# A change to a kernel

A Trainium2 kernel in raw Bass. Each change is traced through the code before it is run; then its result is given, and at the end why.

## The inputs

From the reference program:

~~~python
kernel_name = 'mk_adj_resnorm_d2_adj_r2_372e08'
_drawn_inputs = setup_inputs
def setup_inputs(seed: int=0):
    np.random.seed(seed)
    _w = jnp.asarray
    def _rec_inputs():
        import jax
        import jax.numpy as jnp
        _gk = jax.random.key(seed)
        x = -0.0004776 + 1.001 * jax.random.normal(jax.random.fold_in(_gk, 1), (1354, 512), jnp.float32)
        _a = jax.random.bernoulli(jax.random.fold_in(_gk, 2), 0.0118168, (1354, 1354))
        _a = jnp.logical_or(_a, jnp.eye(1354, dtype=bool))
        _af = _a.astype(jnp.float32)
        adj = _af
        return (x, adj)
    x, adj = _rec_inputs()
    def _L0_gnn_setup():
        import jax, jax.numpy as jnp
        import numpy as np
        N, H, E, HEADS = (1500, 512, 10000, 8)
        DK = H // HEADS
        key = jax.random.key(seed)
        k1, k2, k3, k4 = jax.random.split(key, 4)
        inst_feature = jax.random.normal(k1, (N, H), dtype=jnp.float32)
        rel_pair_index = jax.random.randint(k2, (E, 2), 0, N, dtype=jnp.int64)
        agg = jnp.zeros((N, N), dtype=jnp.float32)
        agg = agg.at[rel_pair_index[:, 0], rel_pair_index[:, 1]].set(1.0)
        agg = agg.at[jnp.arange(N), jnp.arange(N)].set(1.0)
        std = float(np.sqrt(2.0 / (H + DK)))
        Wq = jax.random.normal(k3, (H, H), dtype=jnp.float32) * std
        Wk = jax.random.normal(k4, (H, H), dtype=jnp.float32) * std
        bq = jnp.zeros((H,), dtype=jnp.float32)
        bk = jnp.zeros((H,), dtype=jnp.float32)
        return {'inst_feature': inst_feature, 'aggregator_matrix': agg, 'rel_pair_index': rel_pair_index, 'Wq': Wq, 'bq': bq, 'Wk': Wk, 'bk': bk}
    _L0_gnn_all = _L0_gnn_setup()
    _L0_gnn_in = {k: v for k, v in _L0_gnn_all.items() if k in ('rel_pair_index', 'Wq', 'bq', 'Wk', 'bk')}
    del _L0_gnn_all
    def _L1_gnn_setup():
        import jax, jax.numpy as jnp
        import numpy as np
        N = 4096
        D = 512
        def adjacent_mat(adj):
            adj = adj + jnp.eye(adj.shape[0], dtype=adj.dtype)
            deg = jnp.sum(adj, axis=1)
            dinv = jnp.where(deg > 0, deg ** (-0.5), 0.0).astype(adj.dtype)
            return dinv[:, None] * adj * dinv[None, :]
        key = jax.random.key(seed)
        k1, k2 = jax.random.split(key)
        x = jax.random.normal(k1, (N, D), dtype=jnp.float32)
        Coefficient2 = 1e-08 * jnp.ones((N, N), dtype=jnp.float32)
        A = jax.random.uniform(k2, (N, N), dtype=jnp.float32)
        return {'x': x, 'Coefficient2': Coefficient2, 'A': A}
    _L1_gnn_all = _L1_gnn_setup()
    _L1_gnn_in = {k: v for k, v in _L1_gnn_all.items() if k in ()}
    del _L1_gnn_all
    return {'x': x, 'adj': adj, 'L0_gnn_rel_pair_index': _L0_gnn_in['rel_pair_index'], 'L0_gnn_Wq': _L0_gnn_in['Wq'], 'L0_gnn_bq': _L0_gnn_in['bq'], 'L0_gnn_Wk': _L0_gnn_in['Wk'], 'L0_gnn_bk': _L0_gnn_in['bk']}
def setup_inputs(seed=0):
    import zlib
    import numpy as np
    out = dict(_drawn_inputs(seed))
    spreads = {'L0_gnn_bq': (0.0, 0.8), 'L0_gnn_bk': (0.0, 0.8)}
    factors = {'L0_gnn_Wq': 4.81, 'L0_gnn_Wk': 4.595}
    for name, (base, spread) in spreads.items():
        noise = np.random.default_rng([zlib.crc32(name.encode()), seed]).standard_normal(out[name].shape)
        drawn = base * np.exp(spread * noise) if base else spread * noise
        out[name] = jnp.asarray(drawn.astype(out[name].dtype))
    for name, factor in factors.items():
        out[name] = (out[name] * factor).astype(out[name].dtype)
    return out
~~~

## The kernel

This version passes the check below. Parts that the changes do not touch are left out, as marked.

~~~python
import concourse.bass as bass
from concourse import mybir
from concourse.alu_op_type import AluOpType as ALU
from contextlib import ExitStack
import numpy as np
ACT = mybir.ActivationFunctionType
AX = mybir.AxisListType
f32, bf16, f16, i32 = mybir.dt.float32, mybir.dt.bfloat16, mybir.dt.float16, mybir.dt.int32
P = 128
N, H = 1354, 512
HEADS = 8
DK = H // HEADS
E = 10000
C = -(-N // P)
NP = C * P
TAIL = N - (C - 1) * P
EC = -(-E // P)
EFULL = E // EC
EREST = E - EFULL * EC
HC = H // P
STAGES = 3
DIAG = 1e-7
EPS = 1e-5
E_ZERO = float(np.exp(-DIAG))
FAR = 1e30
XS, ZS = 2048.0, 64.0
EXPONENT = 0x7F800000
TOP = 127 + 14 + 127
GROUP_A = list(range(0, 6))
GROUP_B = list(range(6, C))
X_LOADS = [(0, 3), (3, 7), (7, C)]
BLOCK = 16
ECP = -(-EC // BLOCK) * BLOCK
HU = H + 3
PARTS = [(0, 6), (6, 9), (9, C)]
AHEAD = list(range(0, 5))
BESIDE = list(range(5, C))
BEFORE_LOOP1B, IN_LOOP2, IN_LOOP3, IN_LOOP4 = 1, 2, 1, 1
ROWS_V = (1, 3, 5)
ROWS_S = tuple(r for r in range(C) if r not in ROWS_V)
SUB, OBJ, USED, SUB1, KEY = range(5)
EX_S, EX_0, EX_D, EX_ONE, EX_FIRST, EX_N = 0, HEADS, 2 * HEADS, 3 * HEADS, 3 * HEADS + 1, 3 * HEADS + 2
class Steps:
    def __init__(self, eng, sem, base=0, by=1):
        self.eng, self.sem, self.base, self.by, self.n = eng, sem, base, by, 0
    def __call__(self, instruction):
        instruction.then_inc(self.sem, self.by)
        self.n += self.by
        self.eng.wait_ge(self.sem, self.base + self.n)
PACK_STEPS, SCORE_STEPS, LOOP2_STEPS, ROW_STEPS, LOOP3_STEPS, SUM_STEPS = 5, 3, 12, 12, 17, 3
LOOP4_STEPS, TOTAL_STEPS = 18, 2
def build(nc, x, adj, adj_t, pairs, wq_t, bq, wk_t, bk, out):
    ctx = ExitStack()
    with ctx:
        ctx.enter_context(nc.allow_non_contiguous_dma(reason="the adjacency's diagonal"))
        def sb(name, shape, dt):
            return ctx.enter_context(nc.sbuf_tensor(name, shape, dt))
        def sem(name):
            return ctx.enter_context(nc.semaphore(name))
        at = sb("at", [P, C, NP], f16)
        bm = sb("bm", [P, C, NP], f16)
        xs = sb("xs", [P, C, H], f32)
        u = sb("u", [P, C, HU], f32)
        terms = sb("terms", [P, 2, C, H], f16)
        work = sb("work", [P, ECP * P], f16)
        stage = sb("stage", [P, STAGES * NP], f32)
        gath = sb("gath", [P, 2, H], f32)
        gath_u = sb("gath_u", [P, HU], f32)
        gath_t = sb("gath_t", [P, 2, HC, P], f32)
        biases = sb("biases", [1, 2, H], f32)
# ... lines 71 to 80 left out
        row_x = words[:, 18 * P + 3 * H:18 * P + 4 * H]
        row_x0 = words[:, 18 * P + 4 * H:18 * P + 5 * H]
        stg = stage[:, :].rearrange("p (s n) -> p s n", s=STAGES)
        w_sb = stage[:, 0:2 * HC * H].rearrange("p (w c n) -> p w c n", w=2, c=HC)
        pair_rows = stage[:, 0:2 * N].rearrange("p (w n) -> p w n", w=2)
        bm_e = stage[:, 2 * N:2 * N + NP // 2].bitcast(f16)
        node_row = stage[:, 2 * N + NP // 2:2 * N + NP].bitcast(f16)
        ident = sb("ident", [P, P], f32)
        ident16 = sb("ident16", [P, P], f16)
        ones = sb("ones", [P, P], f32)
        ones16 = sb("ones16", [P, P], f16)
        above16 = sb("above16", [P, P], f16)
        slot_row = sb("slot_row", [P, P], f16)
        slot_id = sb("slot_id", [P, EC], f32)
        raw = sb("raw", [P, EC, 2], i32)
        pf = sb("pf", [P, EC, 2], f32)
        pg = sb("pg", [P, EC, 2], f32)
        ok = sb("ok", [P, EC], f32)
        ok2 = sb("ok2", [P, EC], f32)
        at_idx = sb("at_idx", [P, EC], i32)
        kept = sb("kept", [P, EC], f32)
        code = sb("code", [P, EC, 3], f16)
        rank = sb("rank", [P, EC], f32)
        onecol = sb("onecol", [P, EC], f32)
        total16 = sb("total16", [P, 1], f16)
        base = sb("base", [P, 2], f32)
        count_i = sb("count_i", [P, 2], i32)
        tiles_i = sb("tiles_i", [P, 1], i32)
        slots = sb("slots", [P, EC, 5], f32)
        scores = sb("scores", [P, EC, HEADS], f32)
        exps = sb("exps", [P, EC, EX_N], f32)
        so = sb("so", [P, 5], f32)
        so_i = sb("so_i", [P, 2], i32)
        other = sb("other", [P, 2], f32)
        ahead = sb("ahead", [P, 1], f32)
        earlier = sb("earlier", [P, 4], f32)
        slot_col = sb("slot_col", [P, P], f32)
        same = sb("same", [P, P], f32)
        same_row = sb("same_row", [P, P], f32)
        same_key = sb("same_key", [P, P], f32)
        s8 = sb("s8", [P, HEADS], f32)
        s_other = sb("s_other", [P, HEADS], f32)
        m8 = sb("m8", [P, HEADS], f32)
        m_new = sb("m_new", [P, HEADS], f32)
        ex = sb("ex", [P, EX_N], f32)
        ex_other = sb("ex_other", [P, EX_N], f32)
        z_sum = sb("z_sum", [P, EX_N], f32)
        zz = sb("zz", [P, HEADS], f32)
        shares = sb("shares", [P, 3, HEADS], f32)
        wcd = sb("wcd", [P, 3], f32)
        coef = sb("coef", [P, 5], f32)
        change = sb("change", [P, EC, 1], f32)
        spot = sb("spot", [P, 3], f32)
        spot_i = sb("spot_i", [P, 1], i32)
        one_z = sb("one_z", [P, C], f32)
        ratio = sb("ratio", [P, C], f32)
        a_ii = sb("a_ii", [P, C], f32)
        row_a = sb("row_a", [P, C], f32)
        col_a = sb("col_a", [P, C], f32)
        squares = sb("squares", [P, 2, C], f32)
        roots = sb("roots", [P, 2, C], f32)
        inverse = sb("inverse", [P, 2, C], f32)
        dinv_x = sb("dinv_x", [P, C], f32)
        dinv_z = sb("dinv_z", [P, C], f32)
        peak = sb("peak", [P, 5], f32)
        peak_i = sb("peak_i", [1, 4], i32)
        scale = sb("scale", [P, 2], f32)
        stats = sb("stats", [P, C, 6], f32)
# ... lines 149 to 154 left out
        ps = ctx.enter_context(nc.psum_tensor("ps", [P, 8, 512], f32))
        u_rows = nc.dram_tensor("u_rows", [N, HU], f32).ap()
        x1_rows = nc.dram_tensor("x1_rows", [N + P, H], f32).ap()
        v_rows = nc.dram_tensor("v_rows", [EC * P, H], f32).ap()
# ... lines 159 to 168 left out
        pool_step = sem("pool_step")
        pool_passed = sem("pool_passed")
        idx_ready = sem("idx_ready")
        kept_in = sem("kept_in")
# ... lines 173 to 192 left out
        u_stored = sem("u_stored")
        nodes_ready = sem("nodes_ready")
        x1_stored = sem("x1_stored")
        l1_step = sem("l1_step")
        score_step = sem("score_step")
        l1_onehot = sem("l1_onehot")
        l1_packed = sem("l1_packed")
        l1_slots = sem("l1_slots")
        idx_taken = sem("idx_taken")
        l1_sub = sem("l1_sub")
        l1_obj = sem("l1_obj")
# ... lines 204 to 238 left out
        l4_x1 = sem("l4_x1")
        l4_x0 = sem("l4_x0")
        l4_bm = sem("l4_bm")
        l4_dz = sem("l4_dz")
        l4_done = sem("l4_done")
# ... lines 244 to 268 left out
        x_rows = x[0:(C - 1) * P, :].rearrange("(c p) d -> p c d", p=P)
        adj_flat = adj_t.rearrange("a b -> (a b)").rearrange("(n o) -> n o", o=1)
        def ax_bank(i):
            return i if i < 8 else i - 3
        def rows_cast(eng, r):
            if r in ROWS_V:
                eng.wait_ge(rows_v, ROWS_V.index(r) + 1)
            else:
                eng.wait_ge(rows_s, ROWS_S.index(r) + 1)
        def loop_tiles(eng):
            eng.wait_ge(tiles_ready, 1)
            return eng.value_load(tiles_i[0:1, 0:1], min_val=1, max_val=EC)
        block = ctx.enter_context(nc.Block())
        @block.sync
        def _(sp):
# ... lines 284 to 292 left out
            for k in range(C):
# ... lines 294 to 296 left out
                rows = P if k < C - 1 else TAIL
                sp.dma_start(stg[0:rows, k % STAGES, 0:N], adj_t[k * P:k * P + rows, :]).then_inc(stage_in[k % STAGES], 16)
            sp.dma_start(a_ii[:, 0:C - 1].rearrange("p (c o) -> p c o", o=1), bass.AP(tensor=adj_t.tensor, offset=0, ap=[[N + 1, P], [P * (N + 1), C - 1], [1, 1]])).then_inc(aii_in, 16)
            sp.dma_start(a_ii[0:TAIL, C - 1:C],
                         bass.AP(tensor=adj_t.tensor, offset=(C - 1) * P * (N + 1), ap=[[N + 1, TAIL], [1, 1]])).then_inc(aii_in, 16)
            sp.dma_start(biases[0:1, 0, :], bq.rearrange("(o n) -> o n", o=1)).then_inc(bias_in, 16)
            sp.dma_start(biases[0:1, 1, :], bk.rearrange("(o n) -> o n", o=1)).then_inc(bias_in, 16)
            for r in range(C):
# ... lines 305 to 310 left out
                rows = P if r < C - 1 else TAIL
                sp.dma_start(stg[0:rows, n % STAGES, 0:N], adj[r * P:r * P + rows, :]).then_inc(stage_in[n % STAGES], 16)
            sp.wait_ge(rows_s, len(ROWS_S))
            sp.wait_ge(rows_v, len(ROWS_V))
            sp.dma_start(w_sb[:, 0, :, :], wq_t.rearrange("(c p) n -> p c n", p=P)).then_inc(w_in, 16)
            sp.dma_start(w_sb[:, 1, :, :], wk_t.rearrange("(c p) n -> p c n", p=P)).then_inc(w_in, 16)
            for m, (lo, hi) in enumerate(PARTS):
# ... lines 318 to 321 left out
                for i in range(lo, hi):
                    rows = P if i < C - 1 else TAIL
                    sp.wait_ge(x1_ready, i + 1)
                    sp.dma_start(x1_rows[i * P:i * P + rows, :], xs[0:rows, i, :]).then_inc(x1_stored, 16)
            tiles = loop_tiles(sp)
            sp.wait_ge(x1_fixed, tiles * 16)
            sp.sem_inc(s_passed, 1)
            sp.wait_ge(xt_lo, C)
            for i in range(C):
                rows = P if i < C - 1 else TAIL
                sp.dma_start(xs[0:rows, i, :], x1_rows[i * P:i * P + rows, :]).then_inc(x1_in, 16)
            for i in range(C):
                rows = P if i < C - 1 else TAIL
                sp.wait_ge(scaled, i + 1)
                sp.dma_start(out[i * P:i * P + rows, :], xs[0:rows, i, :]).then_inc(out_done, 16)
            sp.wait_ge(out_done, 16 * C)
        @block.gpsimd
        def _(pool):
            step = Steps(pool, pool_step)
            for t in (ident, ident16, above16):
                v = 1.0 if t is above16 else 0.0
                pool.memset(t[:, :], v).then_inc(pool_step, 1)
                step.n += 1
            pool.wait_ge(pool_step, step.n)
            for t in (ident, ident16):
                pool.affine_select(out=t[:, :], in_=t[:, :], compare_op=ALU.not_equal, fill=1.0, base=0,
                                   pattern=[[-1, P]], channel_multiplier=1).then_inc(consts, 1)
            pool.affine_select(out=above16[:, :], in_=above16[:, :], compare_op=ALU.is_gt, fill=0.0, base=0,
                               pattern=[[1, P]], channel_multiplier=-1).then_inc(consts, 1)
            imp = dict(allow_small_or_imprecise_dtypes=True)
            pool.iota(slot_row[:, :], pattern=[[1, P]], base=1, channel_multiplier=0, **imp).then_inc(consts, 1)
            pool.iota(slot_id[:, :], pattern=[[P, EC]], base=0, channel_multiplier=1, **imp).then_inc(consts, 1)
            pool.iota(slot_col[:, :], pattern=[[1, P]], base=0, channel_multiplier=0, **imp).then_inc(consts, 1)
            pool.wait_ge(idx_ready, 1)
            for c in range(EC):
                pool.indirect_dma_start(out=kept[:, c:c + 1], out_offset=None, in_=adj_flat,
                                        in_offset=bass.IndirectOffsetOnAxis(ap=at_idx[:, c:c + 1], axis=0)).then_inc(kept_in, 16)
            def pool_wait(signal, value):
                pool.wait_ge(signal, value)
                pool.sem_inc(pool_passed, 1)
            tiles = loop_tiles(pool)
            def take_indices(t, n):
                pool.tensor_copy(so_i[:, :], slots[:, bass.ds(t, 1), 0:2].rearrange("p o f -> p (o f)")).then_inc(idx_taken, 1)
                pool_wait(idx_taken, n)
            def gather_x(w, done):
                pool.indirect_dma_start(out=gath[:, w, :], out_offset=None, in_=x,
                                        in_offset=bass.IndirectOffsetOnAxis(ap=so_i[:, w:w + 1], axis=0)).then_inc(done, 16)
            with pool.Fori(0, tiles) as t:
                pool_wait(l1_slots, t + 1)
                take_indices(t, t + 1)
                gather_x(1, l1_obj)
                gather_x(0, l1_sub)
                pool_wait(l1_tile, t + 2)
            pool.wait_ge(u_stored, 16 * C)
            pool.sem_inc(pool_passed, 1)
            with pool.Fori(0, tiles) as t:
                take_indices(t, tiles + t + 1)
                pool.indirect_dma_start(out=gath_u[:, :], out_offset=None, in_=u_rows,
                                        in_offset=bass.IndirectOffsetOnAxis(ap=so_i[:, 0:1], axis=0)).then_inc(l3_u, 16)
                gather_x(1, l3_obj)
                gather_x(0, l3_sub)
                pool_wait(l3_tile, t + 1)
                pool.dma_start(v_rows[bass.ts(t, P), :], prod).then_inc(v_stored, 16)
                pool_wait(v_stored, t * 16 + 16)
                pool.sem_inc(prod_free, 1)
            pool.iota(node_row, pattern=[[1, NP]], base=0, channel_multiplier=0, **imp).then_inc(nodes_ready, 1)
            pool.wait_ge(x1_stored, 16 * C)
            pool.sem_inc(pool_passed, 1)
            with pool.Fori(0, tiles) as t:
                pool_wait(l4_tile, t + 1)
                take_indices(t, tiles * 2 + t + 1)
                pool.indirect_dma_start(out=row_x0, out_offset=None, in_=x1_rows[0:N, :],
                                        in_offset=bass.IndirectOffsetOnAxis(ap=so_i[:, 0:1], axis=0)).then_inc(l4_x0, 16)
                for w, matrix in ((0, adj), (1, adj_t)):
                    pool.indirect_dma_start(out=pair_rows[:, w, :], out_offset=None, in_=matrix,
                                            in_offset=bass.IndirectOffsetOnAxis(ap=so_i[:, 0:1], axis=0)).then_inc(l4_bm, 16)
                with pool.Fori(0, tiles) as o:
                    pool.dma_start(v_other, v_rows[bass.ts(o, P), :]).then_inc(l4_v, 16)
                    pool_wait(l4_sum, t * tiles + o + 1)
                pool_wait(l4_x0, t * 16 + 16)
                pool_wait(l4_x1, t + 1)
                pool.indirect_dma_start(out=x1_rows, out_offset=bass.IndirectOffsetOnAxis(ap=spot_i[:, 0:1], axis=0),
                                        in_=row_x, in_offset=None).then_inc(x1_fixed, 16)
                pool_wait(x1_fixed, t * 16 + 16)
                pool.sem_inc(row_free, 1)
        @block.scalar
        def _(act):
            act.wait_ge(scale_ready, 1)
            for k in range(C):
                act.activation(terms[:, 0, k, :], xs[:, k, :], ACT.Copy, scale=scale[:, 0:1]).then_inc(x_hi, 1)
                if k % 2 == 0:
                    act.wait_ge(stage_in[k % STAGES], 16 * (k // STAGES + 1))
                    rows = P if k < C - 1 else TAIL
                    if k == C - 1:
                        act.wait_ge(pads, 11)
                    act.activation(at[0:rows, k, 0:N], stg[0:rows, k % STAGES, 0:N], ACT.Copy,
                                   accum_out=col_a[0:rows, k:k + 1]).then_inc(at_even, 1)
            def ax_evacuate(i, bank):
                act.wait_ge(ax_done, i + 1)
                act.activation(u[:, i, 0:H], ps[:, bank, :], ACT.Copy, scale=scale[:, 1:2]).then_inc(ax_out, 1)
            def adj_rows(r):
                n = C + r
                rows = P if r < C - 1 else TAIL
                act.wait_ge(stage_in[n % STAGES], 16 * (n // STAGES + 1))
                act.activation(bm[0:rows, r, 0:N], stg[0:rows, n % STAGES, 0:N], ACT.Copy,
                               accum_out=row_a[0:rows, r:r + 1]).then_inc(rows_s, 1)
            for r in (0, 2, 4):
                adj_rows(r)
            for i in GROUP_A:
                ax_evacuate(i, i)
            def roots_of(m):
                lo, hi = PARTS[m]
                act.wait_ge(var0, m + 1)
                act.activation(roots[:, :, lo:hi], squares[:, :, lo:hi], ACT.Sqrt).then_inc(std0, 1)
            def dense_norm(m):
                act.wait_ge(nmr_ready, m + 1)
                for i in range(*PARTS[m]):
                    act.activation(xs[:, i, :], xs[:, i, :], ACT.Identity, scale=inverse[:, 0, i:i + 1],
                                   bias=nmr[:, i:i + 1]).then_inc(x1_ready, 1)
            def high_terms(m):
                act.wait_ge(x1_ready, PARTS[m][1])
                for i in range(*PARTS[m]):
                    act.activation(terms[:, 0, i, :], xs[:, i, :], ACT.Copy, scale=dinv_x[:, i:i + 1]).then_inc(xt_hi, 1)
# ... lines 445 to 463 left out
            def bx_evacuate(i):
                act.wait_ge(bx_done, i + 1)
                act.activation(u[:, i, 0:H], ps[:, i % 5, :], ACT.Copy).then_inc(bx_out, 1)
# ... lines 467 to 482 left out
            act.activation(warm[:, :], warm[:, :], ACT.Sqrt).then_inc(warmed, 1)
            for i in BESIDE[:-IN_LOOP4]:
                bx_evacuate(i)
            with act.Fori(0, tiles) as t:
                act.wait_ge(l4_var, t + 1)
                act.activation(coef[:, 4:5], coef[:, 3:4], ACT.Sqrt, bias=eps_c[:, 0:1]).then_inc(l4_root, 1)
                with act.If(t < 1):
                    for i in BESIDE[-IN_LOOP4:]:
                        bx_evacuate(i)
            for i in range(C):
# ... lines 493 to 498 left out
        def _(pe):
            def together_step(k, first, last, bank_free, ready, matrix, done, chunks=GROUP_A):
                ready(k)
                for i in chunks:
                    if first:
                        bank_free(i)
                    for s in range(2):
                        m = pe.matmul(ps[:, i, :], matrix[:, k, i * P:(i + 1) * P], terms[:, s, k, :],
                                      start=first and s == 0, stop=last and s == 1)
                    if last:
                        m.then_inc(done, 1)
            def in_turn(first, last, bank_free, bank_of, matrix, done):
                def one_chunk(i):
                    bank_free(i)
                    for k in range(C):
                        for s in range(2):
                            m = pe.matmul(ps[:, bass.ds(bank_of(i), 1), :].rearrange("p o d -> p (o d)"),
                                          matrix[:, k, bass.ts(i, P)], terms[:, s, k, :],
                                          start=(k == 0 and s == 0), stop=(k == C - 1 and s == 1))
                    m.then_inc(done, 1)
                if last - first == 1:
                    one_chunk(first)
                else:
                    with pe.Fori(first, last) as i:
                        one_chunk(i)
            pe.wait_ge(consts, 6)
            pe.wait_ge(peak_found, 1)
            pe.transpose(ps[0:1, 7, 0:P], peak[:, 0:1], ident[:, :]).then_inc(peak_row, 1)
            pe.wait_ge(pads, 11)
            pe.wait_ge(scale_found, 1)
            pe.matmul(ps[:, 7, P:P + 2], ones[0:1, :], peak_i[0:1, 2:4].bitcast(f32), start=True, stop=True).then_inc(scale_row, 1)
            for k in range(C):
                pe.wait_ge(at_odd if k % 2 else at_even, k // 2 + 1)
                together_step(k, k == 0, k == C - 1, lambda i: None, lambda k: pe.wait_ge(x_lo, k + 1), at, ax_done)
            in_turn(6, 8, lambda i: None, lambda i: i, at, ax_done)
            in_turn(8, C, lambda i: pe.wait_ge(ax_out, i - 2), lambda i: i - 3, at, ax_done)
            pe.wait_ge(ax_out, 5)
            def bx_step(k):
                together_step(k, k == 0, k == C - 1, lambda i: None, lambda k: pe.wait_ge(xt_lo, k + 1), bm, bx_done, AHEAD)
            def bx_chunks(first, n):
                for i in BESIDE[first:first + n]:
                    in_turn(i, i + 1, lambda i: pe.wait_ge(bx_out, i - 4), lambda i: i % 5, bm, bx_done)
            for k in range(0, 7):
                pe.wait_ge(bm_ready, k + 1)
                bx_step(k)
            pe.wait_ge(base_in, 1)
            pe.wait_ge(ax_out, C)
            pe.matmul(ps[:, 5, 0:1], above16[:, :], total16[:, :], start=True, stop=True)
            pe.matmul(ps[:, 5, 1:2], ones16[:, :], total16[:, :], start=True, stop=True).then_inc(base_done, 1)
            pe.wait_ge(bm_ready, C)
            for k in range(7, C):
                bx_step(k)
            tiles = loop_tiles(pe)
            with pe.Fori(0, tiles) as t:
                for c in range(EC):
                    if c % BLOCK == 0:
                        pe.wait_ge(l1_onehot, t * (ECP // BLOCK) + c // BLOCK + 1)
                    m = pe.matmul(ps[:, 7, 0:3], onehot[:, c // BLOCK, :, c % BLOCK], code[:, c, :], start=(c == 0), stop=(c == EC - 1))
                m.then_inc(l1_packed, 1)
            pe.wait_ge(w_in, 32)
            pe.wait_ge(bias_in, 32)
            bx_chunks(0, BEFORE_LOOP1B)
            with pe.Fori(0, tiles) as t:
                pe.wait_ge(l1_tile, t + 1)
                for w, got in ((1, l1_obj), (0, l1_sub)):
                    pe.wait_ge(got, 16 * t + 16)
                    for c in range(HC):
                        m = pe.transpose(ps[:, 5 if w else 7, c * P:(c + 1) * P], gath[:, w, c * P:(c + 1) * P], ident[:, :])
                    m.then_inc(l1_turned, 1)
                for n, (w, done) in enumerate(((1, l1_k), (0, l1_q))):
                    pe.matmul(ps[:, 5 + w, :], ones[0:1, :], biases[0:1, w, :], start=True, stop=False)
                    pe.wait_ge(l1_turned_sb, 2 * t + 1 + n)
                    for c in range(HC):
                        m = pe.matmul(ps[:, 5 + w, :], gath_t[:, w, c, :], w_sb[:, w, c, :], start=False, stop=(c == HC - 1))
                    m.then_inc(done, 1)
            with pe.Fori(0, tiles) as t:
                with pe.Fori(0, tiles) as o:
                    pe.wait_ge(id_diag, t * tiles + o + 1)
                    pe.matmul(ps[:, 7, 0:2 * P], ones[:, :], words[:, 8 * P:10 * P], start=True, stop=True).then_inc(id_row, 1)
                    pe.wait_ge(s_diag, t * tiles + o + 1)
                    for g in range(2):
                        m = pe.matmul(ps[:, 5 + g, :], ones[:, :], words[:, g * 512:(g + 1) * 512], start=True, stop=True)
                    m.then_inc(s_row, 1)
                with pe.If(t < 1):
                    bx_chunks(BEFORE_LOOP1B, IN_LOOP2)
            with pe.Fori(0, tiles) as t:
                pe.wait_ge(l3_diag, t + 1)
                pe.matmul(ps[:, 7, 0:P], ones[:, :], diag[:, 8, :], start=True, stop=True).then_inc(l3_row, 1)
                with pe.Fori(0, tiles) as o:
                    pe.wait_ge(l3_same, t * tiles + o + 1)
                    pe.matmul(ps[:, 6, 0:EX_N], same[:, :], ex_other[:, :], start=True, stop=True).then_inc(l3_sum, 1)
                with pe.If(t < 1):
                    bx_chunks(BEFORE_LOOP1B + IN_LOOP2, IN_LOOP3)
            placed = BEFORE_LOOP1B + IN_LOOP2 + IN_LOOP3
            bx_chunks(placed, len(BESIDE) - placed - IN_LOOP4)
            def change_product(c, done, added, before):
                if c >= 2:
                    pe.wait_ge(added, before + c - 1)
                for s in range(2):
                    m = pe.matmul(ps[:, 6 + c % 2, :], bm_e[:, c * P:(c + 1) * P], dz[:, s, :], start=(s == 0), stop=(s == 1))
                m.then_inc(done, 1)
            with pe.Fori(0, tiles) as t:
                with pe.If(t > 0):
                    pe.wait_ge(l4_dz, t + 1)
                    for c in range(C):
                        change_product(c, l4_done, l4_added, t * C)
                pe.wait_ge(l4_diag, t + 1)
                pe.matmul(ps[:, 7, 0:P], ones[:, :], diag[:, 8, :], start=True, stop=True).then_inc(l4_row, 1)
                with pe.Fori(0, tiles) as o:
                    pe.wait_ge(l4_v, (t * tiles + o) * 16 + 16)
                    pe.wait_ge(l4_same, t * tiles + o + 1)
                    pe.matmul(ps[:, 6, :], same[:, :], v_other, start=True, stop=True).then_inc(l4_sum, 1)
                with pe.If(t < 1):
                    bx_chunks(len(BESIDE) - IN_LOOP4, IN_LOOP4)
            pe.wait_ge(l4_dz, tiles + 1)
            change_product(0, last_done, last_added, 0)
            change_product(1, last_done, last_added, 0)
            pe.wait_ge(bx_out, C)
            for k in range(C):
                if k + 2 < C:
                    change_product(k + 2, last_done, last_added, 0)
                together_step(k, k == 0, k == C - 1, lambda i: None, lambda k: pe.wait_ge(zt_lo, k + 1), at, y_done)
            pe.wait_ge(last_added, C)
            in_turn(6, 8, lambda i: None, lambda i: i, at, y_done)
            in_turn(8, C, lambda i: pe.wait_ge(y_added, i - 7), lambda i: i - 8, at, y_done)
        @block.vector
        def _(dve):
# ... lines 626 to 632 left out
            dve.memset(at[:, C - 1, :], 0.0).then_inc(pads, 1)
            dve.memset(at[:, 0:C - 1, N:NP], 0.0).then_inc(pads, 1)
            dve.memset(bm[:, C - 1, :], 0.0).then_inc(pads, 1)
            dve.memset(bm[:, 0:C - 1, N:NP], 0.0).then_inc(pads, 1)
            dve.memset(ones[:, :], 1.0).then_inc(pads, 1)
            dve.sem_inc(prod_free, 1)
            dve.sem_inc(row_free, 1)
            dve.sem_inc(l1_tile, 1)
            dve.sem_inc(l4_dz, 1)
            dve.sem_inc(l4_done, C)
            dve.sem_inc(l4_added, C)
            main(dve.memset(ones16[:, :], 1.0))
            main(dve.memset(onecol[:, :], 1.0))
# ... lines 646 to 668 left out
            main(dve.tensor_reduce(peak[0:1, 4:5], ps[0:1, 7, 0:P], AX.X, ALU.max))
            main(dve.tensor_scalar(peak_i[:, 0:1], peak[0:1, 4:5].bitcast(i32), EXPONENT, None, ALU.bitwise_and))
            main(dve.tensor_scalar(peak_i[:, 1:2], peak_i[:, 0:1], float(32 << 23), None, ALU.max))
            main(dve.tensor_scalar(peak_i[:, 2:3], peak_i[:, 1:2], -1.0, float(TOP << 23), ALU.mult, ALU.add))
# ... lines 673 to 687 left out
            def dense_finish(m):
                lo, hi = PARTS[m]
                dve.wait_ge(std0, m + 1)
                main(dve.reciprocal(inverse[:, :, lo:hi], roots[:, :, lo:hi]))
                dve.tensor_scalar(dinv_x[:, lo:hi], inverse[:, 1, lo:hi], XS, None, ALU.mult).then_inc(v_step, 1)
                dve.tensor_scalar(dinv_z[:, lo:hi], inverse[:, 1, lo:hi], 0.5 * ZS / XS, None, ALU.mult).then_inc(v_step, 1)
                dve.scalar_tensor_tensor(nmr[:, lo:hi], mv[:, lo:hi, 0], -1.0, inverse[:, 0, lo:hi], ALU.mult, ALU.mult).then_inc(v_step, 1)
                dve.tensor_scalar(u[:, lo:hi, H + 2], inverse[:, 1, lo:hi], XS, None, ALU.mult).then_inc(v_step, 1)
                main.n += 4
                dve.wait_ge(v_step, main.n)
                dve.sem_inc(nmr_ready, 1)
                dve.sem_inc(counts_ready, 1)
            def low_term(i):
                dve.wait_ge(xt_hi, i + 1)
                dve.scalar_tensor_tensor(terms[:, 1, i, :], xs[:, i, :], dinv_x[:, i:i + 1], terms[:, 0, i, :],
                                         ALU.mult, ALU.subtract).then_inc(xt_lo, 1)
            def two_way(first, last):
                for r in range(first, last):
                    if r in ROWS_V:
                        n = C + r
                        dve.wait_ge(stage_in[n % STAGES], 16 * (n // STAGES + 1))
                        dve.tensor_scalar(bm[:, r, 0:N], stg[:, n % STAGES, 0:N], 1.0, 0.0, ALU.mult, ALU.add,
                                          accum_out=row_a[:, r:r + 1]).then_inc(rows_v, 1)
                    rows_cast(dve, r)
                    main(dve.tensor_tensor(bm[:, r, :], bm[:, r, :], at[:, r, :], ALU.add))
                    dve.scalar_tensor_tensor(bm[:, r, r * P:(r + 1) * P], ident16[:, :], 2.0, bm[:, r, r * P:(r + 1) * P],
                                             ALU.mult, ALU.add).then_inc(bm_ready, 1)
# ... lines 715 to 742 left out
            def low_terms(first, last):
                for i in range(first, last):
                    low_term(i)
# ... lines 746 to 761 left out
            dve.wait_ge(base_done, 1)
            main(dve.tensor_copy(base[:, :], ps[:, 5, 0:2]))
            main(dve.scalar_tensor_tensor(rank[:, :], rank[:, :], base[:, 0:1], ok[:, :], ALU.add, ALU.mult))
            main(dve.tensor_scalar(count_i[:, 0:1], base[:, 1:2], 1.0, float(P - 1), ALU.max, ALU.add))
            dve.tensor_scalar(tiles_i[:, :], count_i[:, 0:1], 7, None, ALU.logical_shift_right).then_inc(tiles_ready, 1)
            tiles = loop_tiles(dve)
            def held(t, table):
                return table[:, bass.ds(t, 1), :].rearrange("p o f -> p (o f)")
            def spread(columns, n):
                return columns.rearrange("p (h o) -> p h o", o=1).to_broadcast([P, n, P])
            def eyes(n):
                return ident[:, :].rearrange("p (o s) -> p o s", o=1).to_broadcast([P, n, P])
            with dve.Fori(0, tiles) as t:
# ... lines 775 to 785 left out
                step(dve.tensor_scalar(so[:, SUB1:SUB1 + 1], so[:, SUB:SUB + 1], so[:, USED:USED + 1], -1.0, ALU.add, ALU.add))
                dve.tensor_copy(held(t, slots), so[:, :]).then_inc(l1_slots, 1)
                step(dve.tensor_scalar(rank[:, :], rank[:, :], -float(P), None, ALU.add))
                assert step.n == PACK_STEPS, step.n
                dve.wait_ge(l1_slots, t + 1)
            with dve.Fori(0, tiles) as t:
                step = Steps(dve, score_step, t * SCORE_STEPS)
                step(dve.tensor_copy(so[:, :], held(t, slots)))
                dve.wait_ge(l1_q, t + 1)
                dve.wait_ge(l1_k_sb, t + 1)
# ... lines 796 to 801 left out
            with dve.Fori(0, tiles) as t:
                step = Steps(dve, l2_step, t * LOOP2_STEPS)
                dve.tensor_copy(so[:, :], held(t, slots)).then_inc(l2_step, 1)
                dve.tensor_copy(s8[:, :], held(t, scores)).then_inc(l2_step, 1)
                dve.memset(m8[:, :], DIAG).then_inc(l2_step, 1)
                dve.memset(earlier[:, :], 0.0).then_inc(l2_step, 1)
                step.n = 4
                step(dve.tensor_copy(ahead[:, :], slot_id[:, bass.ds(t, 1)]))
                dve.sem_inc(v_passed, 1)
                with dve.Fori(0, tiles) as o:
                    turn = t * tiles + o
                    one = Steps(dve, row_step, turn * ROW_STEPS)
                    dve.tensor_copy(s_other[:, :], held(o, scores)).then_inc(row_step, 1)
                    one.n += 1
                    one(dve.tensor_copy(other[:, :], held(o, slots)[:, SUB1:KEY + 1]))
                    dve.tensor_tensor(diag[:, 8:10, :], eyes(2), spread(other[:, :], 2), ALU.mult).then_inc(id_diag, 1)
                    dve.tensor_tensor(diag[:, 0:HEADS, :], eyes(HEADS), spread(s_other[:, :], HEADS), ALU.mult).then_inc(s_diag, 1)
# ... lines 819 to 822 left out
                    dve.tensor_scalar(same[:, :], same_row[:, :], -1.0, FAR, ALU.add, ALU.mult).then_inc(row_step, 1)
                    dve.wait_ge(row_step, one.base + one.n)
                    one.n += 1
                    dve.scalar_tensor_tensor(same_row[:, :], slot_col[:, :], ahead[:, :], same_row[:, :], ALU.is_lt, ALU.mult,
# ... lines 827 to 842 left out
                step(dve.tensor_scalar(ex[:, EX_D:EX_D + HEADS], m8[:, :], -1.0, DIAG, ALU.mult, ALU.add))
                dve.sem_inc(l2_arg, 1)
                step(dve.tensor_scalar(ex[:, EX_ONE:EX_ONE + 1], earlier[:, 1:2], 0.0, so[:, USED:USED + 1], ALU.is_equal, ALU.mult))
                step(dve.tensor_scalar(ex[:, EX_FIRST:EX_FIRST + 1], earlier[:, 0:1], 0.0, so[:, USED:USED + 1], ALU.is_equal, ALU.mult))
# ... lines 847 to 850 left out
            with dve.Fori(0, tiles) as t:
                step = Steps(dve, l3_step, t * LOOP3_STEPS)
                step(dve.tensor_copy(so[:, :], held(t, slots)))
                dve.tensor_scalar(diag[:, 8, :], ident[:, :], so[:, SUB1:SUB1 + 1], None, ALU.mult).then_inc(l3_diag, 1)
                dve.memset(z_sum[:, :], 0.0).then_inc(l3_step, 1)
                step.n += 1
                step(dve.tensor_copy(ex[:, :], held(t, exps)))
                dve.wait_ge(l3_row, t + 1)
                dve.sem_inc(v_passed, 1)
                with dve.Fori(0, tiles) as o:
                    turn = t * tiles + o
                    one = Steps(dve, sum_step, turn * SUM_STEPS)
                    dve.tensor_copy(ex_other[:, :], held(o, exps)).then_inc(sum_step, 1)
                    one.n += 1
                    one(dve.tensor_copy(other[:, 0:1], held(o, slots)[:, SUB1:SUB1 + 1]))
                    dve.tensor_scalar(same[:, :], ps[:, 7, 0:P], other[:, 0:1], None, ALU.is_equal).then_inc(l3_same, 1)
                    dve.wait_ge(l3_sum, turn + 1)
# ... lines 868 to 891 left out
            with dve.Fori(0, tiles) as t:
                with dve.If(t > 0):
                    dve.wait_ge(bx_out, C)
                    for c in range(C):
                        dve.wait_ge(l4_done, C * t + c + 1)
                        dve.tensor_tensor(u[:, c, 0:H], u[:, c, 0:H], ps[:, 6 + c % 2, :], ALU.add).then_inc(l4_added, 1)
                    dve.wait_ge(l4_added, C * t + C)
                    dve.sem_inc(v_passed, 1)
                dve.sem_inc(l4_tile, 1)
                step = Steps(dve, l4_step, t * LOOP4_STEPS)
                step(dve.tensor_copy(so[:, :], held(t, slots)))
                dve.tensor_scalar(diag[:, 8, :], ident[:, :], so[:, SUB1:SUB1 + 1], None, ALU.mult).then_inc(l4_diag, 1)
                dve.wait_ge(row_free, t + 1)
# ... lines 905 to 911 left out
                step(dve.tensor_copy(spot_i[:, :], spot[:, 2:3]))
                dve.wait_ge(nodes_ready, 1)
                step(dve.tensor_scalar(bm_e[:, :], node_row, so[:, SUB:SUB + 1], 2.0, ALU.is_equal, ALU.mult))
                dve.wait_ge(l4_bm, t * 32 + 32)
                step(dve.tensor_tensor(pair_rows[:, 0, :], pair_rows[:, 0, :], pair_rows[:, 1, :], ALU.add))
                step(dve.tensor_tensor(bm_e[:, 0:N], bm_e[:, 0:N], pair_rows[:, 0, :], ALU.add))
                dve.wait_ge(l4_row, t + 1)
                dve.sem_inc(v_passed, 1)
                with dve.Fori(0, tiles) as o:
                    turn = t * tiles + o
                    one = Steps(dve, total_step, turn * TOTAL_STEPS)
                    one(dve.tensor_copy(other[:, 0:1], held(o, slots)[:, SUB1:SUB1 + 1]))
                    dve.tensor_scalar(same[:, :], ps[:, 7, 0:P], other[:, 0:1], None, ALU.is_equal).then_inc(l4_same, 1)
                    dve.wait_ge(l4_sum, turn + 1)
                    one(dve.tensor_tensor(row_x, row_x, ps[:, 6, :], ALU.subtract))
                    assert one.n == TOTAL_STEPS, one.n
                dve.sem_inc(v_passed, 1)
                step(dve.bn_stats(stats[:, 0, :], row_x))
                dve.sem_inc(v_passed, 1)
                step(dve.bn_aggr(coef[:, 2:4], stats[:, 0, :]))
                dve.sem_inc(l4_var, 1)
                dve.wait_ge(l4_root, t + 1)
                step(dve.reciprocal(coef[:, 1:2], coef[:, 4:5]))
                step(dve.tensor_scalar(row_x, row_x, coef[:, 2:3], coef[:, 1:2], ALU.subtract, ALU.mult))
                dve.sem_inc(l4_x1, 1)
                dve.wait_ge(l4_x0, t * 16 + 16)
                step(dve.tensor_tensor(row_x0, row_x, row_x0, ALU.subtract))
                step(dve.tensor_scalar(dz[:, 0, :], row_x0, coef[:, 0:1], None, ALU.mult))
                step(dve.scalar_tensor_tensor(dz[:, 1, :], row_x0, coef[:, 0:1], dz[:, 0, :], ALU.mult, ALU.subtract))
                dve.sem_inc(l4_dz, 1)
                assert step.n == LOOP4_STEPS, step.n
            for i in range(C + 1):
# ... lines 944 to 964 left out
def kernel(x, adj, L0_gnn_rel_pair_index, L0_gnn_Wq, L0_gnn_bq, L0_gnn_Wk, L0_gnn_bk):
# ... lines 966 to 968 left out
    laid_out = {
        "x": np.ascontiguousarray(x),
        "adj": np.ascontiguousarray(adj),
        "adj_t": np.ascontiguousarray(np.asarray(adj).T),
        "pairs": np.ascontiguousarray(L0_gnn_rel_pair_index),
        "wq_t": np.ascontiguousarray(np.asarray(L0_gnn_Wq).T),
# ... lines 975 to 979 left out
    args = [nc.dram_tensor(f"in_{k}", a.shape, mybir.dt.from_np(a.dtype), kind="ExternalInput").ap() for k, a in laid_out.items()]
    out = nc.dram_tensor("out", (N, H), f32, kind="ExternalOutput").ap()
# ... lines 982 to 985 left out
~~~

## The check

Each version is built for the chip and then run in the instruction-level simulator with its race detector on. The run must end, and the outputs must be finite and agree with the reference within bounds. A version can fail by a data race, a semaphore race, a deadlock, NaN or inf, wrong values, a read of memory that it has not written, or a refusal by the build. The simulator fills memory that was never written with NaN and refuses most reads of bytes that still belong to an earlier tile.

## Change 1, to the kernel above

~~~diff
--- before.py
+++ after.py
@@ -35,7 +35,8 @@
 PARTS = [(0, 6), (6, 9), (9, C)]
 AHEAD = list(range(0, 5))
 BESIDE = list(range(5, C))
-BEFORE_LOOP1B, IN_LOOP2, IN_LOOP3, IN_LOOP4 = 1, 2, 1, 1
+STEPS_TO_RANKS, STEPS_TO_PACK = 6, 9
+BEFORE_QK, AFTER_QK, IN_LOOP2, IN_LOOP3, IN_LOOP4 = 1, 1, 1, 1, 1
 ROWS_V = (1, 3, 5)
 ROWS_S = tuple(r for r in range(C) if r not in ROWS_V)
 SUB, OBJ, USED, SUB1, KEY = range(5)
@@ -372,10 +373,17 @@
                 gather_x(1, l1_obj)
                 gather_x(0, l1_sub)
                 pool_wait(l1_tile, t + 2)
+            def gather_rows():
+                for dst, matrix, done in ((row_x0, x1_rows[0:N, :], l4_x0), (pair_rows[:, 0, :], adj, l4_bm), (pair_rows[:, 1, :], adj_t, l4_bm)):
+                    pool.indirect_dma_start(out=dst, out_offset=None, in_=matrix,
+                                            in_offset=bass.IndirectOffsetOnAxis(ap=so_i[:, 0:1], axis=0)).then_inc(done, 16)
+            pool.iota(node_row, pattern=[[1, NP]], base=0, channel_multiplier=0, **imp).then_inc(nodes_ready, 1)
+            pool.wait_ge(x1_stored, 16 * C)
             pool.wait_ge(u_stored, 16 * C)
-            pool.sem_inc(pool_passed, 1)
+            take_indices(0, tiles + 1)
+            gather_rows()
             with pool.Fori(0, tiles) as t:
-                take_indices(t, tiles + t + 1)
+                take_indices(t, tiles + t + 2)
                 pool.indirect_dma_start(out=gath_u[:, :], out_offset=None, in_=u_rows,
                                         in_offset=bass.IndirectOffsetOnAxis(ap=so_i[:, 0:1], axis=0)).then_inc(l3_u, 16)
                 gather_x(1, l3_obj)
@@ -384,17 +392,11 @@
                 pool.dma_start(v_rows[bass.ts(t, P), :], prod).then_inc(v_stored, 16)
                 pool_wait(v_stored, t * 16 + 16)
                 pool.sem_inc(prod_free, 1)
-            pool.iota(node_row, pattern=[[1, NP]], base=0, channel_multiplier=0, **imp).then_inc(nodes_ready, 1)
-            pool.wait_ge(x1_stored, 16 * C)
-            pool.sem_inc(pool_passed, 1)
             with pool.Fori(0, tiles) as t:
                 pool_wait(l4_tile, t + 1)
-                take_indices(t, tiles * 2 + t + 1)
-                pool.indirect_dma_start(out=row_x0, out_offset=None, in_=x1_rows[0:N, :],
-                                        in_offset=bass.IndirectOffsetOnAxis(ap=so_i[:, 0:1], axis=0)).then_inc(l4_x0, 16)
-                for w, matrix in ((0, adj), (1, adj_t)):
-                    pool.indirect_dma_start(out=pair_rows[:, w, :], out_offset=None, in_=matrix,
-                                            in_offset=bass.IndirectOffsetOnAxis(ap=so_i[:, 0:1], axis=0)).then_inc(l4_bm, 16)
+                take_indices(t, tiles * 2 + t + 2)
+                with pool.If(t > 0):
+                    gather_rows()
                 with pool.Fori(0, tiles) as o:
                     pool.dma_start(v_other, v_rows[bass.ts(o, P), :]).then_inc(l4_v, 16)
                     pool_wait(l4_sum, t * tiles + o + 1)
@@ -538,7 +540,7 @@
             def bx_chunks(first, n):
                 for i in BESIDE[first:first + n]:
                     in_turn(i, i + 1, lambda i: pe.wait_ge(bx_out, i - 4), lambda i: i % 5, bm, bx_done)
-            for k in range(0, 7):
+            for k in range(0, STEPS_TO_RANKS):
                 pe.wait_ge(bm_ready, k + 1)
                 bx_step(k)
             pe.wait_ge(base_in, 1)
@@ -546,7 +548,7 @@
             pe.matmul(ps[:, 5, 0:1], above16[:, :], total16[:, :], start=True, stop=True)
             pe.matmul(ps[:, 5, 1:2], ones16[:, :], total16[:, :], start=True, stop=True).then_inc(base_done, 1)
             pe.wait_ge(bm_ready, C)
-            for k in range(7, C):
+            for k in range(STEPS_TO_RANKS, STEPS_TO_PACK):
                 bx_step(k)
             tiles = loop_tiles(pe)
             with pe.Fori(0, tiles) as t:
@@ -557,7 +559,9 @@
                 m.then_inc(l1_packed, 1)
             pe.wait_ge(w_in, 32)
             pe.wait_ge(bias_in, 32)
-            bx_chunks(0, BEFORE_LOOP1B)
+            for k in range(STEPS_TO_PACK, C):
+                bx_step(k)
+            bx_chunks(0, BEFORE_QK)
             with pe.Fori(0, tiles) as t:
                 pe.wait_ge(l1_tile, t + 1)
                 for w, got in ((1, l1_obj), (0, l1_sub)):
@@ -571,6 +575,7 @@
                     for c in range(HC):
                         m = pe.matmul(ps[:, 5 + w, :], gath_t[:, w, c, :], w_sb[:, w, c, :], start=False, stop=(c == HC - 1))
                     m.then_inc(done, 1)
+            bx_chunks(BEFORE_QK, AFTER_QK)
             with pe.Fori(0, tiles) as t:
                 with pe.Fori(0, tiles) as o:
                     pe.wait_ge(id_diag, t * tiles + o + 1)
@@ -580,7 +585,7 @@
                         m = pe.matmul(ps[:, 5 + g, :], ones[:, :], words[:, g * 512:(g + 1) * 512], start=True, stop=True)
                     m.then_inc(s_row, 1)
                 with pe.If(t < 1):
-                    bx_chunks(BEFORE_LOOP1B, IN_LOOP2)
+                    bx_chunks(BEFORE_QK + AFTER_QK, IN_LOOP2)
             with pe.Fori(0, tiles) as t:
                 pe.wait_ge(l3_diag, t + 1)
                 pe.matmul(ps[:, 7, 0:P], ones[:, :], diag[:, 8, :], start=True, stop=True).then_inc(l3_row, 1)
@@ -588,8 +593,8 @@
                     pe.wait_ge(l3_same, t * tiles + o + 1)
                     pe.matmul(ps[:, 6, 0:EX_N], same[:, :], ex_other[:, :], start=True, stop=True).then_inc(l3_sum, 1)
                 with pe.If(t < 1):
-                    bx_chunks(BEFORE_LOOP1B + IN_LOOP2, IN_LOOP3)
-            placed = BEFORE_LOOP1B + IN_LOOP2 + IN_LOOP3
+                    bx_chunks(BEFORE_QK + AFTER_QK + IN_LOOP2, IN_LOOP3)
+            placed = BEFORE_QK + AFTER_QK + IN_LOOP2 + IN_LOOP3
             bx_chunks(placed, len(BESIDE) - placed - IN_LOOP4)
             def change_product(c, done, added, before):
                 if c >= 2:
~~~

### Trace

1. The diff, hunk by hunk.
 - Constants: `STEPS_TO_RANKS, STEPS_TO_PACK = 6, 9`; the chunk counts become 1, 1, 1, 1, 1 under new names.
 - Pool, before loop 3: new `gather_rows` (writes `row_x0` and both `pair_rows`; increments `l4_x0`, `l4_bm`), with the iota of `node_row` and the wait on `x1_stored` moved up. A first `take_indices(0, tiles + 1)` and a `gather_rows()` are added.
 - Pool, loops 3 and 4: `idx_taken` targets rise by one; loop 4 gathers only for `t > 0`.
 - PE: `bx_step` splits 0..5, 6..8, 9..10, with the last part after the pack loop. Chunk 6 moves from loop 2 to after the Q/K loop. Banks 0 to 4, semaphores `bx_done` and `bx_out`.

2. PE steps. `range(0,6)`, `range(6,9)` and `range(9,11)` cover k = 0..10 once. `start` falls only at k = 0 and `stop` at k = 10. The accumulation occupies banks 0 to 4; the interleaved rank matmuls use bank 5 and the pack matmuls bank 7. Does a `start` there clear open groups? The Trainium skill's PSUM page limits the clear to one bank and the written quadrants, so banks 0 to 4 keep their bits. Each step still waits on `xt_lo`, and `bm_ready` for all C precedes steps 6 to 10.

3. PE chunks. BESIDE is 5..10. Before Q/K: chunk 5. After it: 6. In loop 2: 7. In loop 3: 8. `placed` = 4, and 6 - 4 - 1 = 1 places chunk 9. Loop 4 uses `len(BESIDE) - IN_LOOP4` = 5, which is chunk 10. Each appears once, in order.

4. Can an earlier chunk deadlock? Chunk 5 waits for `bx_out` ≥ 1 before Q/K, as before. Chunk 6 waits for `bx_out` ≥ 2 before loop 2, which is earlier than before. The ScalarE lines that evacuate AHEAD are left out. The old chunk 5 already required the first evacuation ahead of Q/K, and all five AHEAD chunks finish in the one k = 10 step, now before Q/K too. Nothing printed makes evacuation 1 depend on loop 2, so no cycle is shown.

5. `idx_taken` arithmetic with tiles = 1: loop 1 reaches 1, the early call 2, loop 3 waits for 1 + 0 + 2 = 3, and loop 4 for 2 + 0 + 2 = 4. With tiles = 3: loop 1 1..3, early 4, loop 3 5..7, loop 4 8..10. The counts agree.

6. `l4_bm` and `l4_x0`. Early gather: 32 and 16. DVE at t = 0 waits for `t * 32 + 32` = 32 and `t * 16 + 16` = 16. At t = 1 the gather under `pool.If(t > 0)` brings 64 and 32. A middle trip and the last agree likewise.

7. Do the early writes hit live bytes in `stage`? `pair_rows` covers columns 0..2707 and `node_row` 3412..4115, while `w_sb` covers 0..4095. Pool has passed `pool_wait(l1_tile, t + 2)` for the last t. The increment sits in left-out DVE lines, but PE waits on `l1_tile` before its next transposes overwrite bank 5, which held q, so the signal has to follow the use of `l1_q`. All `w_sb` reads then precede it. The stage casts precede the weight loads through `rows_s` and `rows_v`. `bm_e` (2708..3411) is not touched early.

8. `row_x0` is words 18P + 4H = 4352 to 4863. `onehot` used the area in the pack loop, whose reads finish before `l1_slots`. Loop 2 prints uses at words 0..10P; the remaining aliases are left out and are not guessed at.

9. `x1_rows`: the early gather follows `x1_stored` ≥ 16C, and the scatter at t = 0 follows `pool_wait(l4_x0, 16)`. For t = 1 the gather follows `pool_wait(x1_fixed, ...)` of the earlier trip. Stale rows are excluded. The stores depend on `x1_ready`, not on Pool, so the earlier wait closes no cycle. The dropped `pool.sem_inc(pool_passed, 1)` has no printed waiter.

10. The index tile `so_i`. The early call runs `pool.tensor_copy(so_i[:, :], ...)`, waits for `idx_taken`, and `gather_rows()` issues three indirect DMAs with `ap=so_i[:, 0:1]`. The next Pool instruction, at t = 0 of loop 3, is `take_indices(t, tiles + t + 2)`, another `tensor_copy` into `so_i`. Is there a wait between? Its own wait on `idx_taken` comes after the write. No `l4_x0` or `l4_bm` wait stands before it; the first such Pool wait is `pool_wait(l4_x0, t * 16 + 16)` in loop 4.

11. What did the old code do at such places? In loop 1 `pool_wait(l1_tile, t + 2)` stands after the gathers; in loop 3 `pool_wait(l3_tile, t + 1)`; in loop 4 `l4_sum` (behind DVE's `l4_bm` wait) and `l4_x0`. Every rewrite of `so_i` followed completion of its readers. The new rewrite follows three unfinished readers.

12. Does Pool program order close it? DVE does overwrite `same_row` just behind a reader with no wait on that reader. The Trainium skill's GPSIMD page says consecutive Pool instructions are not a barrier between Q7 cores, and that a pair of cores generates SWDGE descriptors, while a `tensor_copy` is split over eight cores by partition. Core 2 may therefore write partitions 32..47 of `so_i` while the descriptor pair is still reading indices. At t = 0 the bytes written equal the old ones, since both come from slot tile 0, so values stay right; an access race does not depend on equal values. With a second tile, t = 1 is held back by `l3_tile`, whose increment is in left-out lines.

13. A remaining doubt: if the index read counts as finished when Pool executes the DMA instruction, queue order would hide the overlap. The printed lines do not settle that.

14. Weighing: counts, banks, chunks and stage reuse come out consistent. The one unclosed place is the rewrite of `so_i` directly behind `gather_rows()`, with no completion wait. Values would stay right, so the expected first failure is a reported data race on `so_i`; a pass remains possible if the index read is tied to issue.

Verdict before the run: it fails with a data race (chance of passing: 44 in 100).

### Result

The version failed with a data race.

~~~text
RaceCondition: Single-core race (core 0)
WRITE(so_i) without proper synchronization with prior op READ(so_i) that updates l4_bm to 32, but this WRITE only waited on l4_bm >= 0.
Prior Instruction I-504 :  PL DMACopy out=[dt.float32@stage_set+1354:[[4224, 128], [1, 1354]]] in=[dt.float32@in_adj_t_set:[[1354, 1354], [1, 1354]], dt.int32@so_i_set:[[2, 128], [1, 1]], R[Pool_last_index_502]] queue=qPoolDynamic mode=Copy oob_is_err=True cce_op=AluOpType.bypass single_packet=False ant_dge_precooked=False  update:S[l4_bm]+=16
Current Instruction I-510 :  PL TensorCopy out=[dt.int32@so_i_set:[[2, 128], [1, 2]]] in=[dt.float32@slots_set:R[Pool_tmp_515][[395, 128], [1, 2]]]  update:S[idx_taken]++1
~~~

## Trying a fix

Steps 10 to 12 found this fault. Writer I-510 is loop 3's `tensor_copy` into `so_i`. Reader I-504 is the early `adj_t` gather, which brings `l4_bm` to 32. The writer waited only for `l4_bm >= 0`. A separate index tile for the early gathers removes the rewrite and lets them overlap loop 3.

~~~diff
--- before.py
+++ after.py
@@ -113,4 +113,5 @@
         so = sb("so", [P, 5], f32)
         so_i = sb("so_i", [P, 2], i32)
+        first_i = sb("first_i", [P, 2], i32)
         other = sb("other", [P, 2], f32)
         ahead = sb("ahead", [P, 1], f32)
@@ -362,6 +363,6 @@
                 pool.sem_inc(pool_passed, 1)
             tiles = loop_tiles(pool)
-            def take_indices(t, n):
-                pool.tensor_copy(so_i[:, :], slots[:, bass.ds(t, 1), 0:2].rearrange("p o f -> p (o f)")).then_inc(idx_taken, 1)
+            def take_indices(t, n, index=so_i):
+                pool.tensor_copy(index[:, :], slots[:, bass.ds(t, 1), 0:2].rearrange("p o f -> p (o f)")).then_inc(idx_taken, 1)
                 pool_wait(idx_taken, n)
             def gather_x(w, done):
@@ -374,13 +375,13 @@
                 gather_x(0, l1_sub)
                 pool_wait(l1_tile, t + 2)
-            def gather_rows():
+            def gather_rows(index):
                 for dst, matrix, done in ((row_x0, x1_rows[0:N, :], l4_x0), (pair_rows[:, 0, :], adj, l4_bm), (pair_rows[:, 1, :], adj_t, l4_bm)):
                     pool.indirect_dma_start(out=dst, out_offset=None, in_=matrix,
-                                            in_offset=bass.IndirectOffsetOnAxis(ap=so_i[:, 0:1], axis=0)).then_inc(done, 16)
+                                            in_offset=bass.IndirectOffsetOnAxis(ap=index[:, 0:1], axis=0)).then_inc(done, 16)
             pool.iota(node_row, pattern=[[1, NP]], base=0, channel_multiplier=0, **imp).then_inc(nodes_ready, 1)
             pool.wait_ge(x1_stored, 16 * C)
             pool.wait_ge(u_stored, 16 * C)
-            take_indices(0, tiles + 1)
-            gather_rows()
+            take_indices(0, tiles + 1, first_i)
+            gather_rows(first_i)
             with pool.Fori(0, tiles) as t:
                 take_indices(t, tiles + t + 2)
@@ -397,5 +398,5 @@
                 take_indices(t, tiles * 2 + t + 2)
                 with pool.If(t > 0):
-                    gather_rows()
+                    gather_rows(so_i)
                 with pool.Fori(0, tiles) as o:
                     pool.dma_start(v_other, v_rows[bass.ts(o, P), :]).then_inc(l4_v, 16)
~~~

The early gathers read `first_i` behind its own `idx_taken` wait; it is written once and never rewritten, so loop 3 may refill `so_i`. All counts stay as traced. The new tile needs 8 bytes per partition, and the printed tiles leave a few KiB. The remaining risk is a second fault that the first hid: an alias of `row_x0` in the left-out lines used during loops 2 or 3, or the earlier PE chunk 6. A pass is more likely. Chance of passing: 77 in 100.

The patched version passed the check.

The run confirms that the separate `first_i` cures the fault. It does not test the hunks singly, show that the gathers overlap loop 3, or cover a chip, where the patched version was not run. No added wait orders loop 3 behind the early gathers, and nothing of the change is given up. The room for the tile was partly a guess, since lines 71 to 80 and 149 to 154 are left out; the build then found the room. At t = 0 loop 4 still copies indices into `so_i` that no gather reads.

## Why change 1 failed

The deciding rule comes from the message: with no drain between, a DMA's index read counts as open until a wait follows its semaphore update, for example directly or through other engines' waits. In the original kernel a Pool wait that follows the gathers' completion stood before each rewrite, as with `l4_sum` (behind DVE's `l4_bm` wait) and `pool_wait(l4_x0, t * 16 + 16)` in loop 4.

Chip harm is unclear: the first trip rewrites equal bytes, and the printed lines do not settle a later trip.

The trace in hindsight. Steps 10 and 11 hold and decide the case. The result settles step 13's doubt for the checker: the index read is not closed at issue. Whether values would have stayed right in the failing version, as step 12 says, was not tested. Step 8's `onehot` overlap, and in steps 7, 11 and 12 what `l1_tile` and `l3_tile` cover, rest on left-out increments or aliases; the patched version leaves those places as they were.

To carry over. When a gather is hoisted ahead of a loop, look for the next rewrite of its index tile and require before it a wait that follows that gather's completion, for example on its own semaphore or through another engine that waited for it, or an explicit Pool drain, or use a separate index tile; equal values and Pool queue order do not satisfy the checker.
